# A change to a kernel

A Trainium2 kernel in raw Bass. Each change is traced through the code before it is run; then its result is given, and at the end why.

## The inputs

From the reference program:

~~~python
kernel_name = 'mk_xattn_seq_d2_seqx_r8_81db83'
~~~

The reference program's inputs, by name, type and shape:

~~~text
x: float32 [64, 64, 256]
ctx_2048: float32 [64, 64, 256]
mask_1x1xSxS2_fc1: float32 [1, 1, 64, 64]
mask_Bx1xSxS2_ff1: float32 [64, 1, 64, 64]
L0_xattn_ln1_s: float32 [256]
L0_xattn_ln1_b: float32 [256]
L0_xattn_w_qkv: float32 [256, 768]
L0_xattn_b_qkv: float32 [768]
L0_xattn_w_ao: float32 [256, 256]
L0_xattn_b_ao: float32 [256]
L0_xattn_ln2_s: float32 [256]
L0_xattn_ln2_b: float32 [256]
L0_xattn_w_q: float32 [256, 256]
L0_xattn_b_q: float32 [256]
L0_xattn_w_kv: float32 [256, 512]
L0_xattn_b_kv: float32 [512]
L0_xattn_w_co: float32 [256, 256]
L0_xattn_b_co: float32 [256]
L0_xattn_ln3_s: float32 [256]
L0_xattn_ln3_b: float32 [256]
L0_xattn_w1: float32 [256, 1024]
L0_xattn_b1: float32 [1024]
L0_xattn_w2: float32 [1024, 256]
L0_xattn_b2: float32 [256]
L1_xattn_ln1_w: float32 [256]
L1_xattn_ln1_b: float32 [256]
L1_xattn_ln2_w: float32 [256]
L1_xattn_ln2_b: float32 [256]
L1_xattn_maa_x: float32 [256]
L1_xattn_maa_w1: float32 [256, 160]
L1_xattn_maa_w2: float32 [5, 32, 256]
L1_xattn_maa_stack: float32 [1, 5, 256]
L1_xattn_time_decay: float32 [256]
L1_xattn_td_w1: float32 [256, 64]
L1_xattn_td_w2: float32 [64, 256]
L1_xattn_u: float32 [32, 8, 1]
L1_xattn_Wr: float32 [256, 256]
L1_xattn_Wk: float32 [256, 256]
L1_xattn_Wv: float32 [256, 256]
L1_xattn_Wg: float32 [256, 256]
L1_xattn_Wo: float32 [256, 256]
L1_xattn_gn_w: float32 [256]
L1_xattn_gn_b: float32 [256]
L1_xattn_ffn_maa_k: float32 [256]
L1_xattn_ffn_maa_r: float32 [256]
L1_xattn_Wfk: float32 [256, 256]
L1_xattn_Wfr: float32 [256, 256]
L1_xattn_Wfv: float32 [256, 256]
~~~

## The kernel

This version passes the check below. Parts that the changes do not touch are left out, as marked.

~~~python
import concourse.bass as bass
from concourse import mybir
from contextlib import ExitStack
import numpy as np
FP32 = mybir.dt.float32
ALU = mybir.AluOpType
ACT = mybir.ActivationFunctionType
AX = mybir.AxisListType
B, S, C = 64, 64, 256
P = 128
HALVES = C // P
TILES = B * S // P
BPT = P // S
NH, HD = 16, 16
# ... lines 15 to 21 left out
COLS = {}
for _name, _n in (("ln1_s", 2), ("ln1_b", 2), ("b_q_self", 2), ("b_k_self", 2), ("b_v_self", 2),
# ... lines 24 to 26 left out
                  ("time_decay", 2), ("u", 2), ("gn_w", 2), ("gn_b", 2), ("ffn_maa_k", 2),
                  ("ffn_maa_r", 2)):
    COLS[_name] = (sum(n for _, n in COLS.values()), _n)
NCOLS = sum(n for _, n in COLS.values())
def ds(t, n):
    return bass.ds(t * n, n)
def later(n):
    return not isinstance(n, int) or n > 0
# ... lines 35 to 38 left out
def col(core, name, i):
    return core.cols[:, COLS[name][0] + i:COLS[name][0] + i + 1]
X_PARTS = (2, 2, 4, 4, 4, 4, 4, 4, 4)
def begin_loads(core):
# ... lines 43 to 45 left out
    core.loads = {
        "tables": [(core.cols[:, :], dram["cols"]), (core.ident[:, :], dram["ident"]),
# ... lines 48 to 59 left out
    core.load_counts = {phase: 16 * len(group) for phase, group in core.loads.items()}
def attention(core, ctx):
    nc = core.nc
    LN_S, LN_B = ("ln1_s", "ln2_s"), ("ln1_b", "ln2_b")
    B_K, B_V = ("b_k_self", "b_k_cross"), ("b_v_self", "b_v_cross")
# ... lines 65 to 76 left out
    def sb(name, shape):
        return ctx.enter_context(nc.sbuf_tensor(f"att_{name}", shape, FP32))
# ... lines 79 to 102 left out
    names = ("xn_ready xnT_ready ln_ready q_ready k_ready q_copied k_copied v_ready v_copied scores_ready masked biased "
             "max_ready shifted probs_ready probsT_ready probsT_copied out_ready recip_ready heads_ready "
             "headsT_ready headsT_copied proj_ready x_ready bias_added enc_loaded q_bias_set masks_set zeroed eps_set "
             "stats_ready norm_step var_ready logged rstd_ready norm_ready").split()
    (xn_ready, xnT_ready, ln_ready, q_ready, k_ready, q_copied, k_copied, v_ready, v_copied, scores_ready, masked, biased,
     max_ready, shifted, probs_ready, probsT_ready, probsT_copied, out_ready, recip_ready, heads_ready,
     headsT_ready, headsT_copied, proj_ready, x_ready, bias_added, enc_loaded, q_bias_set, masks_set, zeroed, eps_set,
# ... lines 110 to 112 left out
    def there(k, t):
        return not isinstance(t, int) or 0 <= k * TILES + t < ALL
# ... lines 115 to 135 left out
    def sync_part(sp):
# ... lines 137 to 146 left out
        def load_x(i):
            cols = slice(starts[i] * C, starts[i + 1] * C)
            sp.dma_start(core.x[:, cols], core.dram["x"][:, cols]).then_inc(x_loaded[i], 16)
# ... lines 150 to 168 left out
    def gpsimd_part(pool):
# ... lines 170 to 174 left out
        def add_mask(k, t, u, half):
            bias = core.cross_bias[:, ds(t, S)] if k else core.self_bias[:, :]
# ... lines 177 to 182 left out
            nc.gpsimd.tensor_tensor(zs, zs, bias.unsqueeze(1).to_broadcast([P, PAIRS, S]),
# ... lines 184 to 206 left out
    def tensor_part(pe):
        def attend(k, t, u):
# ... lines 209 to 222 left out
            last.then_inc(out_ready, 1)
# ... lines 224 to 235 left out
        def score(k, t):
# ... lines 237 to 241 left out
            if later(n - 3):
                pe.wait_ge(x_ready, n - 3)
            for half in range(HALVES):
                for g in range(4):
                    rows = slice(32 * g, 32 * (g + 1))
                    for b in range(BPT):
                        cols = slice(b * S, (b + 1) * S)
                        last = nc.tensor.matmul(
                            score_banks[g][cols, half * P:(half + 1) * P].rearrange("p (e k) -> p e k", e=2),
                            qT[rows, half, cols], k_heads[rows, half, :, cols], start=True, stop=True)
# ... lines 252 to 290 left out
        def project_qk(k, t, u):
# ... lines 292 to 297 left out
            for dst, (w, c0), src, done in ((kk, WK[k], KV[k], k_ready), (qh, WQ[k], lnT, q_ready)):
                for half in range(HALVES):
                    for kb in range(HALVES):
                        last = nc.tensor.matmul(
                            dst[:, half * P:(half + 1) * P],
                            w[:, kb, c0 + half * P:c0 + (half + 1) * P], src[:, u % 2, kb, 0:P],
                            start=(kb == 0), stop=(kb == HALVES - 1))
                last.then_inc(done, 1)
        def project_out(k, t):
# ... lines 307 to 311 left out
            if later(n):
                pe.wait_ge(x_ready, n)
# ... lines 314 to 337 left out
    def scalar_part(act):
        def invert_deviations(i):
# ... lines 340 to 343 left out
            nc.scalar.activation(core.norm_tmp[:, 0, part], core.norm_tmp[:, 2, part], ACT.Ln,
                                 bias=core.eps[:, :]).then_inc(logged, 1)
            act.wait_ge(logged, i + 1)
            nc.scalar.activation(core.rstd[:, part], core.norm_tmp[:, 0, part], ACT.Exp, scale=-0.5).then_inc(rstd_ready, 1)
        def normalise(k, t, u):
# ... lines 349 to 355 left out
            nc.scalar.activation(xn[:, u % 2, :], core.x[:, ds(t, C)], ACT.Identity, scale=core.rstd[:, ds(t, 1)],
                                 bias=core.neg_mean[:, ds(t, 1)]).then_inc(xn_ready, 1)
        def copy_ln(k, t, u):
# ... lines 359 to 364 left out
            for half in range(HALVES):
                last = nc.scalar.activation(lnT[:, u % 2, half, :].rearrange("p (n t) -> p n t", t=P),
                                            tr[:, half * P:(half + 1) * P].unsqueeze(1).to_broadcast([P, 2, P]),
                                            ACT.Identity, scale=col(core, LN_S[k], half), bias=col(core, LN_B[k], half))
            last.then_inc(ln_ready, 1)
        def copy_q(k, t):
# ... lines 371 to 374 left out
            for half in range(HALVES):
                last = nc.scalar.activation(qT[:, half, :], qh[:, half * P:(half + 1) * P], ACT.Identity,
                                            scale=HD ** -0.5, bias=core.q_bias[:, k, half:half + 1])
            last.then_inc(q_copied, 1)
        def copy_values(k, t, u):
            n = k * TILES + t
            act.wait_ge(v_ready, n + 1)
            if later(n - 3):
                act.wait_ge(out_ready, n - 3)
# ... lines 384 to 393 left out
        def copy_probs(k, t):
            n = k * TILES + t
            if later(n):
                act.wait_ge(out_ready, n)
# ... lines 398 to 401 left out
        def copy_heads(k, t):
# ... lines 403 to 406 left out
            for half in range(HALVES):
                last = nc.scalar.activation(headsT[:, half, :], hh[:, half * P:(half + 1) * P], ACT.Identity,
                                            bias=col(core, B_V[k], half))
# ... lines 410 to 438 left out
    def vector_part(dve, prepare):
# ... lines 440 to 462 left out
        def variances(i):
# ... lines 464 to 466 left out
            nc.vector.tensor_tensor(b, b, b, ALU.mult).then_inc(norm_step, 1)
            dve.wait_ge(norm_step, 3 * i + 2)
            nc.vector.tensor_scalar(b, b, 0.25, None, ALU.mult).then_inc(norm_step, 1)
            dve.wait_ge(norm_step, 3 * i + 3)
            nc.vector.scalar_tensor_tensor(out=c, in0=a, scalar=1.0 / C, in1=b, op0=ALU.mult,
                                           op1=ALU.add).then_inc(var_ready, 1)
        def shifts(i):
            part = slice(*LN_PARTS[i])
            dve.wait_ge(rstd_ready, i + 1)
            nc.vector.scalar_tensor_tensor(out=core.neg_mean[:, part], in0=core.neg_mean[:, part], scalar=-0.5,
                                           in1=core.rstd[:, part], op0=ALU.mult, op1=ALU.mult).then_inc(norm_ready, 1)
        def apply_mask(k, t, u):
# ... lines 479 to 483 left out
            for half in range(HALVES):
                nc.vector.tensor_tensor(
                    z[:, u % 2, half, :].rearrange("p (g e k) -> p g e k", g=4, e=2),
                    scores[:, :, half * P:(half + 1) * P].rearrange("p g (e k) -> p g e k", e=2),
                    mask.unsqueeze(1).unsqueeze(1).to_broadcast([P, 4, 2, S]), ALU.mult).then_inc(masked, 1)
# ... lines 489 to 493 left out
        def pad_keys(k, t):
# ... lines 495 to 498 left out
            for half in range(HALVES):
                last = nc.vector.scalar_tensor_tensor(
# ... lines 501 to 503 left out
                    scalar=col(core, B_K[k], half),
                    in1=core.parity[:, :, :].unsqueeze(3).to_broadcast([P, 2, BPT, S]), op0=ALU.add, op1=ALU.mult)
            last.then_inc(k_copied, 1)
        def divide(k, t):
            n = k * TILES + t
            dve.wait_ge(out_ready, n + 1)
# ... lines 510 to 514 left out
            nc.vector.tensor_tensor(
                heads[:, :].rearrange("p (r e d) -> p e r d", e=2, d=HD), outs[:, :, :, 0:HD],
                recip[:, :].rearrange("p (e r) -> p e r", e=2).unsqueeze(3).to_broadcast([P, 2, PAIRS, HD]),
                ALU.mult).then_inc(heads_ready, 1)
        def add_residual(k, t):
# ... lines 520 to 523 left out
            nc.vector.tensor_tensor(xt, proj[:, 0:C], xt, ALU.add).then_inc(x_ready, 1)
            dve.wait_ge(x_ready, n + 1)
            nc.vector.bn_stats(core.stats[:, ds(t, 6)], xt).then_inc(stats_ready, 1)
        def cross_masks():
            dve.wait_ge(core.loaded["cross"], core.load_counts["cross"])
            nc.vector.tensor_scalar(core.cross_bias[:, :], core.cross_mask[:, :], -1.0, MASKED, ALU.add,
                                    ALU.mult).then_inc(masks_set, 1)
# ... lines 531 to 566 left out
        for k, kind in enumerate(("self", "cross")):
            b_q = COLS[f"b_q_{kind}"][0]
            last = nc.vector.tensor_scalar_mul(core.q_bias[:, k, :], core.cols[:, b_q:b_q + 2], HD ** -0.5)
        last.then_inc(q_bias_set, 1)
        nc.vector.tensor_scalar(core.self_bias[:, :], core.self_mask[:, :], -1.0, MASKED, ALU.add,
                                ALU.mult).then_inc(masks_set, 1)
# ... lines 573 to 579 left out
    parts.x_ready, parts.norm_ready, parts.first_mlp, parts.all = x_ready, norm_ready, FIRST_MLP, ALL
# ... lines 581 to 586 left out
RUNS = B * S // RT
# ... lines 588 to 602 left out
def late_phase(core, out):
    nc = core.nc
    w = core.w
    with ExitStack() as ctx:
        def sb(name, shape):
            return ctx.enter_context(nc.sbuf_tensor(f"late_{name}", shape, FP32))
# ... lines 609 to 612 left out
        moments = sb("moments", [P, 2 * CH + CH * RH])
        log_var = sb("log_var", [P, CH + CH * RH])
        rstd = sb("rstd", [P, CH + CH * RH])
        neg_mean = sb("neg_mean", [P, CH])
        shift = sb("shift", [P, CH])
        xn = sb("xn", [P, CH, C])
        xa = sb("xa", [P, HALVES, RB, S + 1])
        sx = sb("sx", [P, HALVES, RB, S])
        xin = sb("xin", [P, HALVES, RT])
        mixer_a = sb("mixer_a", [P, RT])
        mixer_b = sb("mixer_b", [P, P])
        mixed = sb("mixed", [P, 2, HALVES, RT])
        xm = sb("xm", [P, 2, HALVES, RT])
        decay_in = sb("decay_in", [P, P])
        decay_exp = sb("decay_exp", [P, HALVES * RB, S])
        gate_tanh = sb("gate_tanh", [P, HALVES * RT])
        gates = core.shared[:, 15888:16912].rearrange("p (a b) -> p a b", b=512)
        kT = core.shared[:, 18448:19472].rearrange("p (a b c d) -> p a b c d", b=2, c=4, d=64)
        rT = sb("rT", [P, 2, HALVES, RT])
        v = core.shared[:, 16912:17936].rearrange("p (a b c) -> p a b c", b=2, c=256)
        v_rep = core.shared[:, 4096:8192].rearrange("p (a b c) -> p a b c", b=8, c=256)
# ... lines 634 to 639 stand in the diff
        centred = core.shared[:, 13840:14352]
        squares = core.shared[:, 14352:14864]
        mean = sb("mean", [P, CH * RH])
        on = core.shared[:, 12816:13328]
        onT = core.shared[:, 13328:13840]
        yT = core.shared[:, 14864:15376]
        small, even, odd, proj, o_bank, mlp = (core.banks[i] for i in (3, 4, 5, 2, 0, 1))
        v_banks = core.banks[6:8]
        ch_xn = core.shared[:, 8192:9216].rearrange("p (a b c) -> p a b c", b=2, c=256)
        ch_xc = core.shared[:, 9216:10256].rearrange("p (a b c d) -> p a b c d", b=2, c=4, d=65)
        ch_sx = core.shared[:, 10256:11280].rearrange("p (a b c d) -> p a b c d", b=2, c=4, d=64)
        ch_relu = core.shared[:, 11280:11792]
        hidden = hT[:, :, :].rearrange("p h t -> p (h t)")
        ch_xk, ch_xr = (hidden[:, i * 2 * HALVES * RT:(i + 1) * 2 * HALVES * RT].rearrange("p (u h t) -> p u h t", u=2, h=HALVES)
                        for i in range(2))
        spare = v_rep[:, :, :, :].rearrange("p c j n -> p (c j n)")
        ch_kk, ch_rr = (spare[:, i * 2 * HALVES * RT:(i + 1) * 2 * HALVES * RT].rearrange("p (u n) -> p u n", u=2)
                        for i in range(2))
        ch_tr, ch_key, ch_recept, ch_value = mlp, proj, v_banks[0], v_banks[1]
        names = ("gxn_ready gxnT_ready gln_ready up_ready gelu_ready down_ready mlp_bias mlp_x run_stats_ready moments_ready "
                 "logged rstd_ready shift_ready "
                 "xn_ready xnT_ready xa_ready u_ready sx_ready xin_ready mixer_ready mixer_tanh mix_ready mixed_ready "
# ... lines 662 to 668 stand in the diff
         xn_ready, xnT_ready, xa_ready, u_ready, sx_ready, xin_ready, mixer_ready, mixer_tanh, mix_ready, mixed_ready,
# ... lines 670 to 676 stand in the diff
        (ch_xn_ready, ch_xnT_ready, ch_xc_ready, ch_sx_ready, ch_mixed_ready, ch_key_ready, ch_relu_ready, ch_kk_ready,
         ch_recept_ready, ch_rr_ready, ch_value_ready, ch_rv_ready, ch_out_ready, stored, stats_ready, norm_step, norm_var,
         norm_logged, norm_rstd, norm_ready) = semaphores(nc, ctx, *(f"ch_{n}" for n in ch_names))
        NORMS = ((0, (RUNS - 3) * CH), ((RUNS - 3) * CH, RUNS * CH))
        att = attention(core, ctx)
        block = ctx.enter_context(nc.Block())
        def norm_of(r):
            return 1 if isinstance(r, int) and r < RUNS - 3 else 2
        def s_is(s, value):
            return isinstance(s, int) and s == value
        def there(r):
            return not isinstance(r, int) or 0 <= r < RUNS
        def runs_by(r):
            return RUNS if isinstance(r, int) and r > RUNS else r
        def bodies(eng, body):
            for s in range(-2, 4):
                body(s, s % 2)
            with eng.Fori(2, (RUNS - 4) // 2) as i:
                body(2 * i, 0)
                body(2 * i + 1, 1)
            for s in range(RUNS - 4, RUNS):
# ... lines 698 to 714 left out
        def _(pool):
# ... lines 716 to 727 left out
                                        xa[:, :, :, 1:S + 1].rearrange("p h b t -> p (h b) t"),
                                        ALU.subtract).then_inc(sx_ready, 1)
            def make_bonus(r, u):
                pool.wait_ge(copied, r * 3 + NR)
                if later(r):
                    pool.wait_ge(bonus_sum_ready, r)
                nc.gpsimd.tensor_tensor(bonus[:, :, :], rT[:, u, :, :],
                                        kT[:, u, :, :, :].rearrange("p h b t -> p h (b t)"),
                                        ALU.mult).then_inc(bonus_ready, 1)
            def mix(r, m):
                pool.wait_ge(mixed_ready, r * NMIX + m + 1)
                if m >= 2:
                    pool.wait_ge(proj_ready, r * NMIX + m - 1)
                nc.gpsimd.tensor_tensor(
                    xm[:, m % 2, :, :].rearrange("p h (b t) -> p (h b) t", t=S),
                    mixed[:, m % 2, :, :].rearrange("p h (b t) -> p (h b) t", t=S),
                    xa[:, :, :, 1:S + 1].rearrange("p h b t -> p (h b) t"), ALU.add).then_inc(xm_ready, 1)
            def read(r, u, n):
                pool.wait_ge(scanned, r * GROUPS_R + n + 1)
                half, _ = group(n)
# ... lines 748 to 753 stand in the diff
                    pool.wait_ge(onT_ready, r)
                heads = rstd[:, CH:].rearrange("p (c h) -> p c h", c=CH)
                nc.gpsimd.tensor_tensor(on[:, :].rearrange("p (c j h) -> p c j h", c=CH, j=RS),
                                        centred[:, :].rearrange("p (c j h) -> p c j h", c=CH, j=RS),
                                        heads.unsqueeze(2).to_broadcast([P, CH, RS, RH]), ALU.mult).then_inc(on_ready, 1)
# ... lines 759 to 764 stand in the diff
                    if n == 5 and there(s + 3):
                        add_mlp_bias(s + 3)
                    if n * JG // JQ == POOL_SUM and there(s):
                        read(s, u, n)
                    if n >= 3 and there(s + 1):
                        mix(s + 1, n - 3)
                if there(s - 1):
                    scale(s - 1)
                if s_is(s, RUNS - 1):
                    ch_shift(0, 0)
                    ch_shift(1, 1)
            def ch_shift(r, u):
                pool.wait_ge(ch_xc_ready, r + 1)
                if later(r - 1):
                    pool.wait_ge(ch_mixed_ready, r - 1)
                nc.gpsimd.tensor_tensor(ch_sx[:, u, :, :, :].rearrange("p h b t -> p (h b) t"),
                                        ch_xc[:, u, :, :, 0:S].rearrange("p h b t -> p (h b) t"),
                                        ch_xc[:, u, :, :, 1:S + 1].rearrange("p h b t -> p (h b) t"),
                                        ALU.subtract).then_inc(ch_sx_ready, 1)
            def channel(s, u):
                if there(s + 2):
# ... lines 786 to 794 stand in the diff
        @block.tensor
        def _(pe):
            attend, transpose_probs, transpose_heads, attention_out = att.tensor(pe)
            def mlp_transpose(g):
                pe.wait_ge(gxn_ready, g + 1)
                if later(g):
                    pe.wait_ge(mlp_x, g)
                for half in range(HALVES):
                    for c in range(CH):
                        a = half * RT + c * P
                        last = nc.tensor.transpose(mlp[:, a:a + P], gxn[:, c, half * P:(half + 1) * P], core.ident[:, :])
                last.then_inc(gxnT_ready, 1)
            def up(g, q):
                if q == 0:
                    pe.wait_ge(gln_ready, g + 1)
                elif q == 1:
                    if later(g - 2):
                        pe.wait_ge(gate_done, g - 2)
                else:
                    pe.wait_ge(gelu_ready, g * HIDDEN + 2 * (q - 1))
                bank = (mlp, proj)[q % 2]
# ... lines 816 to 848 left out
            def mix_pair(r, m):
                if m == 0:
                    pe.wait_ge(mixer_tanh, r + 1)
                    if s_is(r, 0):
                        pe.wait_ge(att.x_ready, att.all)
                    if later(r):
                        pe.wait_ge(bonus_v_ready, r)
                    if later(r - 2):
                        pe.wait_ge(x_ready, r - 2)
# ... lines 858 to 913 left out
            def bonus_sums(r):
                pe.wait_ge(bonus_ready, r + 1)
                pe.wait_ge(u_ready, 1)
                if later(r - 1):
                    pe.wait_ge(onT_copied, r - 1)
# ... lines 919 to 969 left out
            def project_out(r):
                pe.wait_ge(y_ready, r + 1)
                for c in range(CH):
                    for kb in range(HALVES):
                        a = kb * RT + c * P
                        last = nc.tensor.matmul(odd[:, c * C:(c + 1) * C], yT[:, a:a + P], w["WoT"][:, kb, :],
                                                start=(kb == 0), stop=(kb == HALVES - 1))
                last.then_inc(out_ready, 1)
# ... lines 978 to 1051 left out
            def ch_keys(r, u):
                pe.wait_ge(ch_mixed_ready, r + 1)
                if not later(r):
                    pe.wait_ge(gate_done, RUNS)
# ... lines 1056 to 1132 left out
        def _(act):
            exps, copy_probs, copy_heads, invert_attention = att.scalar(act)
            def mlp_normalise(g):
# ... lines 1136 to 1138 left out
                for c in range(CH):
                    t = g * CH + c
                    last = nc.scalar.activation(gxn[:, c, :], core.x[:, ds(t, C)], ACT.Identity,
                                                scale=core.rstd[:, ds(t, 1)], bias=core.neg_mean[:, ds(t, 1)])
                last.then_inc(gxn_ready, 1)
            def mlp_copy_in(g):
# ... lines 1145 to 1147 left out
                for half in range(HALVES):
                    last = nc.scalar.activation(glnT[:, half, :], mlp[:, half * RT:(half + 1) * RT], ACT.Identity,
                                                scale=col(core, "ln3_s", half), bias=col(core, "ln3_b", half))
                last.then_inc(gln_ready, 1)
            def gelu(g, q):
# ... lines 1153 to 1155 left out
                for h in (2 * q, 2 * q + 1):
                    nc.scalar.activation(hT[:, h, :], (mlp, proj)[q % 2][:, (h % 2) * RT:(h % 2 + 1) * RT],
                                         ACT.Gelu_apprx_tanh, bias=col(core, "b1", h)).then_inc(gelu_ready, 1)
            def normalise(r):
                act.wait_ge(rstd_ready, r + 1)
                for c in range(CH):
                    last = nc.scalar.activation(shift[:, c:c + 1], neg_mean[:, c:c + 1], ACT.Copy, scale=rstd[:, c:c + 1])
# ... lines 1163 to 1166 left out
                for c in range(CH):
                    t = r * CH + c
                    last = nc.scalar.activation(xn[:, c, :], core.x[:, ds(t, C)], ACT.Identity,
                                                scale=rstd[:, c:c + 1], bias=shift[:, c:c + 1])
                last.then_inc(xn_ready, 1)
            def copy_in(r):
# ... lines 1173 to 1175 left out
                for half in range(HALVES):
                    last = nc.scalar.activation(xa[:, half, :, 1:S + 1],
                                                small[:, half * RT:(half + 1) * RT].rearrange("p (b t) -> p b t", t=S),
                                                ACT.Identity, scale=col(core, "r_ln1_w", half),
                                                bias=col(core, "r_ln1_b", half))
# ... lines 1181 to 1189 left out
            def copy(r, u, m):
# ... lines 1191 to 1193 left out
                elif m == NG:
                    nc.scalar.activation(gate_tanh[:, :], proj, ACT.Tanh, scale=0.5).then_inc(gate_ready, 1)
# ... lines 1196 to 1217 left out
            def decay(r):
                act.wait_ge(decay_ready, r + 1)
                for half in range(HALVES):
                    last = nc.scalar.activation(decay_exp[:, half * RB:(half + 1) * RB, :].rearrange("p b t -> p (b t)"),
                                                small[:, half * RT:(half + 1) * RT], ACT.Exp,
                                                bias=col(core, "time_decay", half))
                last.then_inc(decay_expd, 1)
            def make_decays(r, u):
                act.wait_ge(decay_expd, r + 1)
                for half in range(HALVES):
                    last = nc.scalar.activation(
                        wT[:, u, half, :, :, 1:S],
                        decay_exp[:, half * RB:(half + 1) * RB, 0:S - 1].unsqueeze(1).to_broadcast([P, JG, RB, S - 1]),
                        ACT.Exp, scale=-1.0)
                last.then_inc(w_ready, 1)
            def set_states(r, q):
                half, j0 = q % HALVES, q // HALVES * JQ
                if later(r):
                    act.wait_ge(summed, r * SUMS + q + 1 - SUMS)
                nc.scalar.activation(
                    st[:, q * PER_SUM:(q + 1) * PER_SUM, :, :, 0].rearrange("p n j b -> p (n j) b"),
                    core.state0[:, half * RS + j0:half * RS + j0 + JQ, ds(r, RB)], ACT.Copy).then_inc(first_states, 1)
            def square(r):
                act.wait_ge(centred_ready, r + 1)
                if later(r):
                    act.wait_ge(var_ready, r)
                nc.scalar.activation(squares[:, :], centred[:, :], ACT.Square, scale=RS ** -0.5).then_inc(sq_ready, 1)
            def copy_on(r):
                act.wait_ge(onT_ready, r + 1)
                if later(r):
# ... lines 1248 to 1254 stand in the diff
                    act.wait_ge(moments_ready, s + 3)
                if there(s - 1):
                    act.wait_ge(var_ready, s)
                if there(s - 2):
                    act.wait_ge(on_ready, s - 1)
                nc.scalar.activation(log_var[:, :], moments[:, CH:CH + CH + CH * RH], ACT.Ln,
                                     bias=core.eps[:, :]).then_inc(logged, 1)
                act.wait_ge(logged, s + 3)
                nc.scalar.activation(rstd[:, :], log_var[:, :], ACT.Exp, scale=-0.5).then_inc(rstd_ready, 1)
            def ch_invert(i):
                part = slice(*NORMS[i])
                act.wait_ge(norm_var, i + 1)
                act.wait_ge(gxn_ready, RUNS)
                nc.scalar.activation(core.norm_tmp[:, 0, part], core.norm_tmp[:, 2, part], ACT.Ln,
                                     bias=core.eps[:, :]).then_inc(norm_logged, 1)
                act.wait_ge(norm_logged, i + 1)
                nc.scalar.activation(core.rstd[:, part], core.norm_tmp[:, 0, part], ACT.Exp, scale=-0.5).then_inc(norm_rstd, 1)
            def ch_normalise(r, u):
                act.wait_ge(norm_ready, norm_of(r))
                if later(r - 1):
                    act.wait_ge(ch_xnT_ready, r - 1)
                for c in range(CH):
                    t = r * CH + c
                    last = nc.scalar.activation(ch_xn[:, u, c, :], core.x[:, ds(t, C)], ACT.Identity,
                                                scale=core.rstd[:, ds(t, 1)], bias=core.neg_mean[:, ds(t, 1)])
                last.then_inc(ch_xn_ready, 1)
            def ch_copy_in(r, u):
# ... lines 1282 to 1284 left out
                for half in range(HALVES):
                    nc.scalar.activation(ch_xc[:, u, half, :, 1:S + 1],
                                         ch_tr[:, half * RT:(half + 1) * RT].rearrange("p (b t) -> p b t", t=S),
                                         ACT.Identity, scale=col(core, "r_ln2_w", half), bias=col(core, "r_ln2_b", half))
                nc.scalar.activation(ch_xc[:, u, :, :, 0], core.state_rows[:, 0, :, ds(r, RB)],
                                     ACT.Copy).then_inc(ch_xc_ready, 1)
            def ch_nonlinear(r, u):
# ... lines 1292 to 1304 left out
                nc.scalar.activation(ch_rr[:, u, :], ch_recept, ACT.Tanh, scale=0.5).then_inc(ch_rr_ready, 1)
# ... lines 1306 to 1312 left out
            def body(s, u):
# ... lines 1314 to 1341 left out
                if s_is(s, -1):
                    act.wait_ge(att.x_ready, att.all)
# ... lines 1344 to 1356 left out
                    make_decays(s + 1, 1 - u)
                    repeat_values(s + 1, 1 - u, 1)
                if s_is(s, -2):
                    invert_attention(att.first_mlp)
                if s_inverts(s):
                    invert_deviations(s)
                if s_is(s, RUNS - 2):
                    ch_invert(0)
                if there(s + 2):
                    normalise(s + 2)
                nc.scalar.preload_act_table_set("gelu_apprx_tanh_and_others")
                if s_is(s, RUNS - 1):
                    ch_copy_in(1, 1)
                if there(s + 1):
                    copy(s + 1, 1 - u, NR)
                if there(s - 1):
                    copy_on(s - 1)
                if there(s + 2):
                    copy_in(s + 2)
            def s_inverts(s):
                return there(s + 2) or there(s - 1)
# ... lines 1378 to 1383 stand in the diff
            mlp_copy_in(0)
            copy_heads(1, end - 2)
            exps(1, end, end % 4)
            nc.scalar.preload_act_table_set("gelu_apprx_tanh_and_others")
            gelu(0, 0)
            copy_probs(1, end)
            gelu(0, 1)
            copy_heads(1, end - 1)
            gelu(0, 2)
            gelu(0, 3)
            mlp_normalise(1)
            copy_heads(1, end)
            bodies(act, body)
            ch_nonlinear(0, 0)
            copy_o(RUNS - 1)
            channel(0, 0)
            square(RUNS - 1)
            nc.scalar.preload_act_table_set("natural_log_exp_and_others")
            invert_deviations(RUNS)
            nc.scalar.preload_act_table_set("gelu_apprx_tanh_and_others")
            channel(1, 1)
            copy_on(RUNS - 1)
            channel(2, 0)
            channel(3, 1)
            nc.scalar.preload_act_table_set("natural_log_exp_and_others")
            ch_invert(1)
            nc.scalar.preload_act_table_set("gelu_apprx_tanh_and_others")
            channel_runs(act, channel)
        @block.vector
        def _(dve):
            def prepare():
                dve.wait_ge(core.loaded["recurrent"], core.load_counts["recurrent"])
                nc.vector.memset(mixer_b[:, :], 0.0).then_inc(mixer_cleared, 1)
                nc.vector.memset(moments[:, :], 1.0).then_inc(moments_cleared, 1)
                nc.vector.memset(wT[:, :, :, :, :, 0].rearrange("p u h j b -> p (u h j b)"), 0.0)
                for half in range(HALVES):
# ... lines 1420 to 1425 stand in the diff
                dve.wait_ge(mlp_bias, g + 1)
                xs = core.x[:, ds(g, CH * C)]
                nc.vector.tensor_tensor(xs, mlp, xs, ALU.add).then_inc(mlp_x, 1)
            def mlp_moments(g):
                dve.wait_ge(mlp_x, g + 1)
                for c in range(CH):
                    last = nc.vector.bn_stats(run_stats[:, c, :], core.x[:, ds(g * CH + c, C)])
                last.then_inc(run_stats_ready, 1)
                dve.wait_ge(run_stats_ready, 2 * g + 1)
                if later(g):
                    dve.wait_ge(shift_ready, g)
                dve.nop(nofuse=True)
                for c in range(CH):
                    last = nc.vector.bn_aggr(moments[:, c:c + CH + 1:CH], run_stats[:, c, :])
                last.then_inc(run_stats_ready, 1)
                dve.wait_ge(run_stats_ready, 2 * g + 2)
                nc.vector.tensor_scalar(neg_mean[:, :], moments[:, 0:CH], -1.0, None, ALU.mult).then_inc(moments_ready, 1)
            def mixer_input(r):
                dve.wait_ge(sx_ready, r + 1)
                if later(r):
                    dve.wait_ge(mixer_ready, r)
                for half in range(HALVES):
                    last = nc.vector.scalar_tensor_tensor(
                        out=xin[:, half, :].rearrange("p (b t) -> p b t", t=S), in0=sx[:, half, :, :],
                        scalar=col(core, "maa_x", half), in1=xa[:, half, :, 1:S + 1], op0=ALU.mult, op1=ALU.add)
                last.then_inc(xin_ready, 1)
            def mix(r, m):
# ... lines 1453 to 1455 left out
                for half in range(HALVES):
                    last = nc.vector.scalar_tensor_tensor(
                        out=mixed[:, m % 2, half, :], in0=(even, odd)[m % 2][:, half * RT:(half + 1) * RT],
                        scalar=col(core, "maa_stack", MIX[m] * HALVES + half),
                        in1=sx[:, half, :, :].rearrange("p b t -> p (b t)"), op0=ALU.add, op1=ALU.mult)
                last.then_inc(mixed_ready, 1)
            def gate(r, u):
                dve.wait_ge(gate_ready, r + 1)
                if later(r - 1):
                    dve.wait_ge(y_ready, r - 1)
                nc.vector.scalar_tensor_tensor(out=gates[:, u, :], in0=gate_tanh[:, :], scalar=1.0, in1=proj,
                                               op0=ALU.add, op1=ALU.mult).then_inc(gate_done, 1)
# ... lines 1468 to 1470 left out
            def scan(r, u, n):
# ... lines 1472 to 1479 left out
                nc.vector.tensor_tensor(
                    st[:, n, :, :, 1:S], v_banks[n % 2].rearrange("p (j b t) -> p j b t", j=JG, t=S)[:, :, :, 0:S - 1],
                    kT[:, u, half, :, 0:S - 1].unsqueeze(1).to_broadcast([P, JG, RB, S - 1]),
                    ALU.mult).then_inc(kv_ready, 1)
                dve.wait_ge(kv_ready, g + 1)
                states = st[:, n, :, :, :].rearrange("p j b t -> p (j b t)")
                nc.vector.tensor_tensor_scan(states, wT[:, u, half, :, :, :].rearrange("p j b t -> p (j b t)"), states,
                                             0.0, ALU.mult, ALU.add).then_inc(scanned, 1)
            def read(r, u, n):
# ... lines 1489 to 1495 left out
                nc.vector.tensor_tensor(states, states, rT[:, u, half, :].unsqueeze(1).to_broadcast([P, JG, RT]),
                                        ALU.mult).then_inc(read_ready, 1)
            def add_bonus(r, u):
# ... lines 1499 to 1502 left out
                nc.vector.tensor_tensor(
# ... lines 1504 to 1506 left out
                    ALU.mult).then_inc(bonus_v_ready, 1)
            def centre(r, u):
                dve.wait_ge(oT_ready, r + 1)
                dve.wait_ge(bonus_v_ready, r + 1)
                nc.vector.tensor_tensor(small, small, bonus_v[:, u, :], ALU.add).then_inc(o_ready, 1)
                dve.wait_ge(o_ready, r + 1)
                nc.vector.tensor_reduce(out=mean[:, :].rearrange("p (c h) -> p c h", c=CH),
                                        in_=small.rearrange("p (c j h) -> p c h j", c=CH, j=RS),
                                        op=ALU.add, axis=AX.X).then_inc(mean_ready, 1)
                dve.wait_ge(mean_ready, r + 1)
                if later(r):
                    dve.wait_ge(on_ready, r)
                for c in range(CH):
                    last = nc.vector.scalar_tensor_tensor(
                        out=centred[:, c * C:(c + 1) * C].rearrange("p (j h) -> p j h", j=RS),
                        in0=mean[:, c * RH:(c + 1) * RH].unsqueeze(1).to_broadcast([P, RS, RH]), scalar=-1.0 / RS,
                        in1=small[:, c * C:(c + 1) * C].rearrange("p (j h) -> p j h", j=RS), op0=ALU.mult, op1=ALU.add)
                last.then_inc(centred_ready, 1)
            def sum_squares(r):
                dve.wait_ge(sq_ready, r + 1)
                if later(r):
                    dve.wait_ge(rstd_ready, r + 3)
# ... lines 1529 to 1540 stand in the diff
                nc.vector.tensor_tensor(xs, odd, xs, ALU.add).then_inc(x_ready, 1)
            def make_stats(r):
                dve.wait_ge(x_ready, r + 1)
                for c in range(CH):
                    t = r * CH + c
                    nc.vector.bn_stats(core.stats[:, ds(t, 6)], core.x[:, ds(t, C)]).then_inc(stats_ready, 1)
            def ch_variances(i):
                part = slice(*NORMS[i])
                stats = core.stats[:, :].rearrange("p (t s) -> p t s", s=6)
                mean_even, m2_even, mean_odd, m2_odd = (stats[:, part, j] for j in (1, 2, 4, 5))
                a, b, c = (core.norm_tmp[:, j, part] for j in range(3))
                dve.wait_ge(stats_ready, NORMS[i][1])
                dve.wait_ge(gxn_ready, RUNS)
                nc.vector.tensor_tensor(a, m2_even, m2_odd, ALU.add)
                nc.vector.tensor_tensor(b, mean_even, mean_odd, ALU.subtract)
                nc.vector.tensor_tensor(core.neg_mean[:, part], mean_even, mean_odd, ALU.add).then_inc(norm_step, 1)
                dve.wait_ge(norm_step, 3 * i + 1)
                nc.vector.tensor_tensor(b, b, b, ALU.mult).then_inc(norm_step, 1)
                dve.wait_ge(norm_step, 3 * i + 2)
                nc.vector.tensor_scalar(b, b, 0.25, None, ALU.mult).then_inc(norm_step, 1)
                dve.wait_ge(norm_step, 3 * i + 3)
                nc.vector.scalar_tensor_tensor(out=c, in0=a, scalar=1.0 / C, in1=b, op0=ALU.mult,
                                               op1=ALU.add).then_inc(norm_var, 1)
            def ch_shifts(i):
                part = slice(*NORMS[i])
                dve.wait_ge(norm_rstd, i + 1)
                nc.vector.scalar_tensor_tensor(out=core.neg_mean[:, part], in0=core.neg_mean[:, part], scalar=-0.5,
                                               in1=core.rstd[:, part], op0=ALU.mult, op1=ALU.mult).then_inc(norm_ready, 1)
            def ch_mix(r, u):
# ... lines 1570 to 1575 left out
                for half in range(HALVES):
                    for dst, name in ((ch_xk, "ffn_maa_k"), (ch_xr, "ffn_maa_r")):
                        last = nc.vector.scalar_tensor_tensor(
                            out=dst[:, u, half, :].rearrange("p (b t) -> p b t", t=S), in0=ch_sx[:, u, half, :, :],
                            scalar=col(core, name, half), in1=ch_xc[:, u, half, :, 1:S + 1], op0=ALU.mult, op1=ALU.add)
                last.then_inc(ch_mixed_ready, 1)
            def ch_finish(r, u):
                dve.wait_ge(ch_value_ready, r + 1)
                dve.wait_ge(ch_rr_ready, r + 1)
                nc.vector.scalar_tensor_tensor(out=ch_rr[:, u, :], in0=ch_rr[:, u, :], scalar=1.0, in1=ch_value,
                                               op0=ALU.add, op1=ALU.mult).then_inc(ch_rv_ready, 1)
                dve.wait_ge(ch_rv_ready, r + 1)
                xs = core.x[:, ds(r, CH * C)]
                nc.vector.scalar_tensor_tensor(out=xs, in0=ch_rr[:, u, :], scalar=0.5, in1=xs, op0=ALU.mult,
                                               op1=ALU.add).then_inc(ch_out_ready, 1)
            def channel(s, u):
                if later(s):
                    ch_finish(s - 1, 1 - u)
                if there(s + 2):
                    ch_mix(s + 2, u)
            def body(s, u):
                if s_is(s, -1):
                    shifts(att.first_mlp)
# ... lines 1599 to 1606 stand in the diff
                        if there(s + 2) and not s_is(s, -2):
                            mlp_residual(s + 2)
                        if there(s + 1):
                            mixer_input(s + 1)
                    if n == 1 and there(s):
                        gate(s, u)
                    if n == 2:
                        if there(s):
                            add_bonus(s, u)
                        if there(s - 2):
                            add_residual(s - 2)
                        if there(s + 2) and not s_is(s, -2):
                            mlp_moments(s + 2)
                    if n == 3 and there(s + 1):
                        mix(s + 1, 0)
                        mix(s + 1, 1)
                    if n == 3 and there(s - 2):
                        make_stats(s - 2)
                    if s_is(s, RUNS - 2) and n == 4:
                        ch_variances(0)
                    if s_is(s, RUNS - 1):
# ... lines 1628 to 1630 left out
                            ch_mix(0, 0)
                    if n == 4:
                        if there(s - 1):
                            centre(s - 1, 1 - u)
                        if there(s + 1):
                            mix(s + 1, 2)
                    if n == 5:
                        if there(s + 1):
                            mix(s + 1, 3)
                        if there(s - 1):
                            sum_squares(s - 1)
                    if n == 6 and there(s + 1):
                        mix(s + 1, 4)
            end = TILES - 1
            dve.wait_ge(moments_cleared, 1)
            for t in range(end - 2, end + 1):
                attention_residual(1, t - 1)
                divide(1, t)
            mlp_residual(0)
            attention_residual(1, end)
            mlp_moments(0)
# ... lines 1652 to 1658 stand in the diff
            centre(RUNS - 1, 1)
# ... lines 1660 to 1666 stand in the diff
            ch_variances(1)
            channel(3, 1)
            ch_shifts(1)
            channel_runs(dve, channel)
            ch_finish(RUNS - 1, 1)
FIRST_WEIGHTS = {"w_qkv": (2, 3 * C), "w_ao": (2, C), "w_q": (2, C), "w_kv": (2, 2 * C), "w_co": (2, C),
                 "w1": (2, F1), "w2": (8, C)}
SECOND_WEIGHTS = {"maa_w1": (2, NMIX * DM), "td_w1": (2, DD), "WrT": (2, C), "WkT": (2, C), "WvT": (2, C),
                  "WgT": (2, C), "WoT": (2, C), "WfkT": (2, C), "WfrT": (2, C), "WfvT": (2, C)}
def build(nc, dram, out):
    core = Core()
    core.nc, core.dram = nc, dram
    with ExitStack() as ctx:
        def sb(name, shape, scope=ctx):
            return scope.enter_context(nc.sbuf_tensor(name, shape, FP32))
        def weights(table, scope):
            for k, (kb, n) in table.items():
                core.weights[k] = sb(k, [P, kb * n], scope)
                core.w[k] = core.weights[k][:, :].rearrange("p (k n) -> p k n", k=kb)
        core.weights, core.w = {}, {}
        core.x = sb("x", [P, TILES * C])
        core.cols = sb("cols", [P, NCOLS])
        core.ident = sb("ident", [P, P])
        core.stats = sb("stats", [P, TILES * 6])
        core.norm_tmp = sb("norm_tmp", [P, 3, TILES])
        core.neg_mean = sb("neg_mean", [P, TILES])
        core.rstd = sb("rstd", [P, TILES])
        core.eps = sb("eps", [P, 1])
        core.psum = ctx.enter_context(nc.psum_tensor("psum", [P, 8 * 512], FP32))
        core.banks = [core.psum[:, i * 512:(i + 1) * 512] for i in range(8)]
        core.head_sum = sb("head_sum", [P, HALVES, P])
        core.maa_w2a, core.maa_w2b = sb("maa_w2a", [P, C]), sb("maa_w2b", [P, CH, C])
        core.td_w2 = sb("td_w2", [P, CH, C])
        core.state_rows = sb("state_rows", [P, 2, HALVES, B])
        core.state0 = sb("state0", [P, HALVES * RS, B])
        core.rows = sb("rows", [P, 3, C])
# ... lines 1703 to 1706 left out
        core.loaded = dict(zip(phases, semaphores(nc, ctx, *(f"{phase}_weights_loaded" for phase in phases))))
        core.shared = sb("shared", [P, 19472])
        core.cross_mask, core.cross_bias = core.shared[:, 4096:6144], core.shared[:, 6144:8192]
        core.parity = sb("parity", [P, 2, BPT])
        core.q_bias = sb("q_bias", [P, 2, HALVES])
        core.self_mask = sb("self_mask", [P, S])
        core.self_bias = sb("self_bias", [P, S])
        core.values = core.shared[:, 16912:18000].rearrange("p (u b r d) -> p u b r d", u=4, b=BPT, r=PAIRS)
# ... lines 1715 to 1719 left out
def lay_out(inputs):
# ... lines 1721 to 1729 left out
    vectors = {"ln1_s": a[L0 + "ln1_s"], "ln1_b": a[L0 + "ln1_b"], "b_q_self": b_qkv[:C], "b_k_self": b_qkv[C:2 * C],
# ... lines 1731 to 1735 left out
               "u": a[L1 + "u"].reshape(-1), "gn_w": by_value_column(a[L1 + "gn_w"]),
               "gn_b": by_value_column(a[L1 + "gn_b"]),
# ... lines 1738 to 1740 left out
    out = {
        "x": rows(a["x"].reshape(B * S, C)),
        "cols": np.ascontiguousarray(np.concatenate([per_channel(vectors[k]) for k in COLS], axis=1)),
# ... lines 1744 to 1777 left out
~~~

## The check

Each version is built for the chip and then run in the instruction-level simulator with its race detector on. The run must end, and the outputs must be finite and agree with the reference within bounds. A version can fail by a data race, a semaphore race, a deadlock, NaN or inf, wrong values, a read of memory that it has not written, or a refusal by the build. The simulator fills memory that was never written with NaN and refuses most reads of bytes that still belong to an earlier tile.

## Change 1, to the kernel above

~~~diff
--- before.py
+++ after.py
@@ -634,6 +634,7 @@
         wT = sb("wT", [P, 2, HALVES, JG, RB, S])
         bonus = core.shared[:, 17936:18448].rearrange("p (a b) -> p a b", b=256)
         u_sum = sb("u_sum", [P, HALVES, RH])
+        half_gn = sb("half_gn", [P, 2, HALVES])
         bonus_v = core.shared[:, 11792:12816].rearrange("p (a b) -> p a b", b=512)
         st = core.shared[:, 0:4096].rearrange("p (a b c d) -> p a b c d", b=2, c=4, d=64)
         o = core.shared[:, 15376:15888]
@@ -662,7 +663,7 @@
                  "xm_ready decay_ready decay_tanh proj_ready copied gate_ready gate_done decay_expd w_ready "
                  "bonus_ready bonus_sum_ready bonus_v_ready v_ready vj_ready kv_ready scanned read_ready pool_read_ready summed "
                  "first_states o_copied oT_ready o_ready mean_ready centred_ready sq_ready var_ready on_ready onT_ready "
-                 "onT_copied y_ready out_ready x_ready moments_cleared mixer_cleared").split()
+                 "onT_copied y_ready out_ready x_ready moments_cleared mixer_cleared half_set").split()
         sem = dict(zip(names, semaphores(nc, ctx, *(f"late_{n}" for n in names))))
         (gxn_ready, gxnT_ready, gln_ready, up_ready, gelu_ready, down_ready, mlp_bias, mlp_x, run_stats_ready, moments_ready,
          logged, rstd_ready, shift_ready,
@@ -670,7 +671,7 @@
          xm_ready, decay_ready, decay_tanh, proj_ready, copied, gate_ready, gate_done, decay_expd, w_ready,
          bonus_ready, bonus_sum_ready, bonus_v_ready, v_ready, vj_ready, kv_ready, scanned, read_ready, pool_read_ready, summed,
          first_states, o_copied, oT_ready, o_ready, mean_ready, centred_ready, sq_ready, var_ready, on_ready, onT_ready,
-         onT_copied, y_ready, out_ready, x_ready, moments_cleared, mixer_cleared) = (sem[n] for n in names)
+         onT_copied, y_ready, out_ready, x_ready, moments_cleared, mixer_cleared, half_set) = (sem[n] for n in names)
         ch_names = ("xn_ready xnT_ready xc_ready sx_ready mixed_ready key_ready relu_ready kk_ready recept_ready rr_ready "
                     "value_ready rv_ready out_ready stored stats_ready norm_step norm_var norm_logged norm_rstd "
                     "norm_ready").split()
@@ -748,6 +749,12 @@
                 states = st[:, n, :, :, :].rearrange("p j b t -> p j (b t)")
                 nc.gpsimd.tensor_tensor(states, states, rT[:, u, half, :].unsqueeze(1).to_broadcast([P, JG, RT]),
                                         ALU.mult).then_inc(pool_read_ready, 1)
+            def apply_gate(r, u):
+                pool.wait_ge(gate_done, r + 1)
+                pool.wait_ge(onT_copied, r + 1)
+                if later(r):
+                    pool.wait_ge(out_ready, r)
+                nc.gpsimd.tensor_tensor(yT[:, :], onT[:, :], gates[:, u, :], ALU.mult).then_inc(y_ready, 1)
             def scale(r):
                 pool.wait_ge(rstd_ready, r + 4)
                 if later(r):
@@ -759,6 +766,8 @@
             def body(s, u):
                 if there(s):
                     make_bonus(s, u)
+                if there(s - 2):
+                    apply_gate(s - 2, u)
                 if there(s + 1):
                     step_back(s + 1)
                 for n in range(GROUPS_R):
@@ -786,9 +795,11 @@
                     ch_shift(s + 2, u)
             add_mlp_bias(0)
             bodies(pool, body)
+            apply_gate(RUNS - 2, 0)
             channel(0, 0)
             scale(RUNS - 1)
             channel(1, 1)
+            apply_gate(RUNS - 1, 1)
             channel(2, 0)
             channel(3, 1)
             channel_runs(pool, channel)
@@ -1248,7 +1259,7 @@
                     act.wait_ge(y_ready, r)
                 for half in range(HALVES):
                     last = nc.scalar.activation(onT[:, half * RT:(half + 1) * RT], even[:, half * RT:(half + 1) * RT],
-                                                ACT.Identity, scale=col(core, "gn_w", half), bias=col(core, "gn_b", half))
+                                                ACT.Identity, scale=half_gn[:, 0, half:half + 1], bias=half_gn[:, 1, half:half + 1])
                 last.then_inc(onT_copied, 1)
             def invert_deviations(s):
                 if there(s + 2):
@@ -1378,6 +1389,7 @@
             end = TILES - 1
             act.wait_ge(mixer_cleared, 1)
             act.wait_ge(moments_cleared, 1)
+            act.wait_ge(half_set, 1)
             act.wait_ge(core.loaded["recurrent"], core.load_counts["recurrent"])
             mlp_normalise(0)
             copy_probs(1, end - 1)
@@ -1420,6 +1432,10 @@
                     last = nc.vector.tensor_scalar(u_sum[:, half, :], core.head_sum[:, half, 0:RH], col(core, "u", half), None,
                                                    ALU.mult)
                 last.then_inc(u_ready, 1)
+            for i, name in enumerate(("gn_w", "gn_b")):
+                c0 = COLS[name][0]
+                last = nc.vector.tensor_scalar(half_gn[:, i, :], core.cols[:, c0:c0 + HALVES], 0.5, None, ALU.mult)
+            last.then_inc(half_set, 1)
             attention_residual, divide, spreads, variances, shifts = att.vector(dve, prepare)
             def mlp_residual(g):
                 dve.wait_ge(down_ready, g + 1)
@@ -1529,12 +1545,6 @@
                 nc.vector.tensor_reduce(out=moments[:, 2 * CH:].rearrange("p (c h) -> p c h", c=CH),
                                         in_=squares[:, :].rearrange("p (c j h) -> p c h j", c=CH, j=RS),
                                         op=ALU.add, axis=AX.X).then_inc(var_ready, 1)
-            def apply_gate(r, u):
-                dve.wait_ge(onT_copied, r + 1)
-                if later(r):
-                    dve.wait_ge(out_ready, r)
-                nc.vector.scalar_tensor_tensor(out=yT[:, :], in0=onT[:, :], scalar=0.5, in1=gates[:, u, :], op0=ALU.mult,
-                                               op1=ALU.mult).then_inc(y_ready, 1)
             def add_residual(r):
                 dve.wait_ge(out_ready, r + 1)
                 xs = core.x[:, ds(r, CH * C)]
@@ -1599,8 +1609,6 @@
                 for n in range(GROUPS_R):
                     if there(s):
                         scan(s, u, n)
-                    if n == 0 and there(s - 2):
-                        apply_gate(s - 2, u)
                     if there(s):
                         read(s, u, n)
                     if n == 0:
@@ -1652,7 +1660,6 @@
             spreads(att.first_mlp)
             variances(att.first_mlp)
             bodies(dve, body)
-            apply_gate(RUNS - 2, 0)
             ch_mix(1, 1)
             add_residual(RUNS - 2)
             make_stats(RUNS - 2)
@@ -1660,7 +1667,6 @@
             channel(0, 0)
             sum_squares(RUNS - 1)
             channel(1, 1)
-            apply_gate(RUNS - 1, 1)
             channel(2, 0)
             add_residual(RUNS - 1)
             make_stats(RUNS - 1)
~~~

### Trace

**Step 1. The hunks in order.**
1. Allocates `half_gn = sb("half_gn", [P, 2, HALVES])`, 4 fp32 per partition.
2. Adds the semaphore name `half_set`.
3. Adds `half_set` to the unpacking, again last.
4. Defines `apply_gate` on the Pool queue, with waits on `gate_done`, `onT_copied` and `out_ready`; it reads `onT` and `gates[:, u, :]`, writes `yT` and increments `y_ready`.
5. Calls `apply_gate(s - 2, u)` in the Pool body after `make_bonus`.
6. Calls `apply_gate(RUNS - 2, 0)` and `apply_gate(RUNS - 1, 1)` in the Pool tail.
7. `copy_on` takes scale and bias from `half_gn` instead of `cols`.
8. The scalar queue waits `half_set >= 1`.
9. The vector queue computes `half_gn` from `core.cols` times 0.5 and increments `half_set`.
10. Removes the vector `apply_gate`.
11. Removes its call in the vector body.
12. Removes its two calls in the vector tail.

**Step 2. Names and arithmetic.** The names string and the tuple both end in `mixer_cleared`, `half_set`, so the unpack agrees. Before, `yT = onT * 0.5 * gates` with `onT = even * gn_w + gn_b`. After, `onT = even * gn_w/2 + gn_b/2` and `yT = onT * gates`. Multiplying by 0.5 is exact apart from underflow, so the values agree. `COLS["gn_w"]` has width 2, which equals HALVES, so `core.cols[:, c0:c0 + HALVES]` is [P, 2], matching `half_gn[:, i, :]`. `half_gn[:, 0, half:half + 1]` is [P, 1], the per-partition form that an ACTIVATE takes.

**Step 3. Legality of the Pool multiply.** `yT`, `onT` and `gates` are all slices of `core.shared`: columns 14864:15376, 13328:13840 and 15888:16912. All are SBUF, each operand 512 columns wide. The Trainium skill bars GpSimd from PSUM, and no PSUM operand appears. The two-operand `tensor_tensor` form is the one Pool already issues. Legal.

**Step 4. Does Pool see finished gates and release them correctly?** Vector `gate(r, u)` ends in `.then_inc(gate_done, 1)`, and Pool waits `gate_done >= r + 1`. For r = 0, at s = 2, the wait is for 1, which gate(0) at s = 0 supplies. For r = 5, at s = 7, it is 6. For RUNS-1 it is RUNS, and the vector body at s = RUNS-1 supplies it. The overwrite of slot u by `gate(r)` waits `y_ready >= r - 1`, which is completion of apply_gate(r-2), the last reader of that slot. Since `y_ready` is attached to the Pool multiply itself, that wait covers all its cores. Ordered.

**Step 5. Do `onT` and `yT` keep their orders?** Pool waits `onT_copied >= r + 1` before reading. `copy_on` for the next run has `act.wait_ge(y_ready, r)` before overwriting `onT`. `yT` is rewritten after `out_ready >= r`, and `project_out` waits `y_ready >= r + 1`. Producer and consumer are linked both ways.

**Step 6. Can the new Pool position close a cycle?** At middle s, vector `gate(s)` at n == 1 needs apply_gate(s-2). Pool reaches that after `make_bonus(s)`, which waits `copied` for run s (issued by scalar in body s-1, `copy(s + 1, 1 - u, NR)`) and `bonus_sum_ready >= s`. apply_gate(s-2) then needs `onT_copied >= s - 1`, from `copy_on(s - 2)` in scalar body s-1, which follows Pool `scale(s - 2)` in Pool body s-1. Nothing there needs vector work after gate(s). In the tail, Pool issues `scale(RUNS - 1)` before `apply_gate(RUNS - 1, 1)`; scalar `copy_on(RUNS - 1)` comes after its `channel(1, 1)`. Pool's preceding `channel(1, 1)` needs `ch_xc_ready` for run 3 through `ch_shift`; the scalar call that supplies it is left out. No cycle appears in what is printed. `bonus_sums` and `project_out` have their tensor-queue placement left out.

**Step 7. Which waits left with the vector `apply_gate`?** The vector queue loses `onT_copied >= r + 1` and `out_ready >= r`. `add_residual(r)` has its own `out_ready >= r + 1`. `centre` has `on_ready >= r`, and `gate` has `y_ready`. The printed vector accesses do not touch `onT` or `yT`. Some left-out lines in `add_bonus` and `read` cannot be checked; no printed access loses its order.

**Step 8. Who writes `cols` before `half_gn` reads it?** `core.cols` is filled by DMA: `"tables": [(core.cols[:, :], dram["cols"]), ...` with a phase semaphore in `core.loaded`. The new lines are
`for i, name in enumerate(("gn_w", "gn_b")):` and
`last = nc.vector.tensor_scalar(half_gn[:, i, :], core.cols[:, c0:c0 + HALVES], 0.5, None, ALU.mult)`.
Is this loop inside `prepare`? `last.then_inc(u_ready, 1)` above it stands at sixteen spaces, inside `prepare`; the new `for` stands at twelve, level with `attention_residual, ... = att.vector(dve, prepare)`. So it is in the body of `_(dve)`. `prepare` is only defined at that point; its `dve.wait_ge(core.loaded["recurrent"], ...)` has not been issued. The call `att.vector(dve, prepare)` comes after the loop.

So the first two instructions on the vector queue in this block are the two `tensor_scalar` reads of `cols`, with no wait before them. Every wait that attention's vector part may hold, such as one before `core.q_bias` is made from `core.cols`, is issued later on the same queue and cannot cover these two.

**Step 9. Could anything else order the load ahead?** The left-out lines of `begin_loads` and of `build` might contain a barrier. What is printed instead is a semaphore per phase and waits by consumers, for example `dve.wait_ge(core.loaded["cross"], core.load_counts["cross"])` and the scalar queue's wait on `"recurrent"`, even for loads issued early. The Trainium skill's DMA page states that only the full completion count says the data has landed, and puts a DMA's fixed cost near 2 µs. A vector instruction with no wait starts well inside that.

**Step 10. Consequence.** The DMA's write of `cols` and the vector read of its `gn_w` and `gn_b` columns are unordered. On the likely timing the read comes first and takes NaN-filled bytes, so `half_gn` would be NaN, then `onT`, `yT` and x. The scalar wait on `half_set` is satisfied regardless; it orders `half_gn` but not its source. The detector meets the unordered pair at the load itself, long before the first `copy_on`.

**Step 11. Weighing.** The Pool move holds up in the printed lines; the setup loop does not. Its missing wait on the tables load is a fault on every schedule. The forecast is a data race on `core.cols`; NaN or a never-written read is the other face of the same fault. A hidden wait on the loads ahead of these reads would clear it.

Verdict before the run: it fails with a data race (chance of passing: 6 in 100).

### Result

The version read memory that it had not written, or went out of bounds.

~~~text
RuntimeError: Attempt to read data for sbuf tensor cols (id: 7) accessed memory that's uninitialized
~~~

## Trying a fix

Step 8 found this fault: the uninitialized sbuf tensor `cols` in the message is what the two unguarded `tensor_scalar` reads into `half_gn` touch. Moving them into `prepare`, after the `u_sum` reads of `cols`, puts them behind the waits that already protect those reads.

~~~diff
--- before.py
+++ after.py
@@ -1433,8 +1433,8 @@
                                                    ALU.mult)
                 last.then_inc(u_ready, 1)
-            for i, name in enumerate(("gn_w", "gn_b")):
-                c0 = COLS[name][0]
-                last = nc.vector.tensor_scalar(half_gn[:, i, :], core.cols[:, c0:c0 + HALVES], 0.5, None, ALU.mult)
-            last.then_inc(half_set, 1)
+                for i, name in enumerate(("gn_w", "gn_b")):
+                    c0 = COLS[name][0]
+                    last = nc.vector.tensor_scalar(half_gn[:, i, :], core.cols[:, c0:c0 + HALVES], 0.5, None, ALU.mult)
+                last.then_inc(half_set, 1)
             attention_residual, divide, spreads, variances, shifts = att.vector(dve, prepare)
             def mlp_residual(g):
~~~

`prepare` already reads the `u` columns of the same tensor safely, so the new reads follow the load. The scalar queue already waits for `mixer_cleared` and `moments_cleared` from `prepare`; its wait on `half_set` adds no new cycle. No allocation or count changes. The first fault could still hide one in the Pool move, since tensor-queue placement is left out, but the printed waits through `mixed_ready` and `rstd_ready` cover reuse of `odd`. Chance of passing: 86 in 100.

The patched version passed the check.

The run confirms that the reads are safe inside `prepare` and that no second fault showed in the simulator; it was not run on a chip. The patch cures the fault: the reads now follow waits already on the vector queue. The Pool move stays whole, and nothing of the change is given up. That those waits cover the "tables" load rests on left-out lines.

## Why change 1 failed

The rule comes from the Trainium skill's DMA page: data has landed only at the full completion count, so a consumer must be ordered after that count, for example by a wait on the load's semaphore or on one that is incremented after such a wait. The two `tensor_scalar` reads had neither before them, nor any other wait. Before the change, `copy_on` read these columns directly, on the scalar queue, after `act.wait_ge(mixer_cleared, 1)` and its wait on the "recurrent" loads. A chip would be harmed likewise: it could scale by stale bytes (not run).

The trace in hindsight. Step 8 found the cause. Step 10 went wrong in ranking its faces: "The detector meets the unordered pair at the load itself". It assumed that the race report comes before the memory check, though the same step says the read "comes first and takes NaN-filled bytes". The stated check lists a read of memory never written as a failure of its own. Step 8's position at the head of the vector queue already pointed to it. Step 10's chain of NaN through `half_gn`, `onT`, `yT` and x was never reached. Step 11 and the verdict repeat the ranking: they forecast a data race and treat the never-written read as "the other face", where the run ended on that read.

Step 6's cycle check rests partly on left-out lines, as it says; the patched version keeps the Pool move and passes.

To carry over. When setup code is added beside a callback such as `prepare`, check by indentation whether it runs inside the callback, and which wait on that queue precedes its first read of a DMA-filled tensor. If the read is issued at the start, expect the simulator to report a never-written read before a race.
